# A change to a kernel

A Trainium2 kernel in Tile for eight cores. Each change is traced through the code before it is run; then its result is given, and at the end why.

## The inputs

From the reference program:

~~~python
kernel_name = 'mk_decoder_preln_d1_seqx_r8_f0275c'
~~~

The reference program's inputs, by name, type and shape, before any split over the cores:

~~~text
x: bfloat16 [8, 128, 256]
fside_S2_0: bfloat16 [128]
ctx_2048: bfloat16 [8, 128, 256]
L0_attn_Wq: bfloat16 [256, 256]
L0_attn_Wk: bfloat16 [256, 64]
L0_attn_Wv: bfloat16 [256, 64]
L0_attn_Wo: bfloat16 [256, 256]
L0_xattn_k: bfloat16 [16, 256]
L0_ffn_w1: bfloat16 [1024, 256]
L0_ffn_w2: bfloat16 [1024, 256]
L0_ffn_w3: bfloat16 [256, 1024]
~~~

## The kernel

This version passes the check below.

~~~python
import numpy as np
import ml_dtypes
import concourse.bass as bass
from concourse import mybir
from concourse.replica_groups import get_cc_xor_peer_info
BF = mybir.dt.bfloat16
F32 = mybir.dt.float32
I16 = mybir.dt.int16
ALU = mybir.AluOpType
ACTF = mybir.ActivationFunctionType
AX = mybir.AxisListType
ENG = mybir.EngineType
NPBF = ml_dtypes.bfloat16
CORES = ("core_a", "core_b", "hbm")
GROUPS = [list(range(8))]
EPS = 1e-5
NEG = -30000.0
WTOT = 1024 * 256
def input_shard_spec():
    return {
        "x": (CORES, None, None),
        "ctx_2048": (CORES, None, None),
        "L0_ffn_w1": (CORES, None),
        "L0_ffn_w2": (CORES, None),
        "L0_ffn_w3": (None, CORES),
    }
def _split3(v):
    v = np.asarray(v, np.float64)
    out = []
    for _ in range(3):
        p = v.astype(NPBF)
        out.append(p)
        v = v - p.astype(np.float64)
    return out
O_I, O_IQ, O_CA, O_CAT = 0, 128, 256, 384
N_A = 512
O_SEL, O_GB = 0, 240
N_B = 368
def _constants():
    a = np.zeros((128, N_A), NPBF)
    b = np.zeros((128, N_B), NPBF)
    eye = np.eye(128)
    a[:, O_I:O_I + 128] = eye
    a[:, O_IQ:O_IQ + 128] = 0.25 * eye
    q = np.arange(128)
    ca = np.where(q[None, :] > q[:, None], NEG, 0.0)
    a[:, O_CA:O_CA + 128] = ca
    a[:, O_CAT:O_CAT + 128] = ca.T
    p = np.arange(128)
    h2, j = p // 64, (p // 8) % 8
    for r in range(128):
        b[r, O_SEL + 112 + h2[r] * 8 + j[r]] = 1.0
    b[:, O_GB:O_GB + 128] = (p[:, None] // 8 == p[None, :] // 8)
    theta = 1.0 / np.float32(10000.0) ** (np.arange(8, dtype=np.float32) / np.float32(8))
    fr = np.outer(np.arange(128, dtype=np.float32), theta.astype(np.float32)).astype(np.float32)
    tab = np.concatenate([np.cos(fr), np.cos(fr), -np.sin(fr), np.sin(fr)], 1).astype(np.float32)
    slopes = 2.0 ** (-8.0 * np.arange(1, 17, dtype=np.float64) / 16)
    pos = np.arange(128.0)
    init = np.zeros((128, 20, 32), NPBF)
    for h in range(16):
        s3 = _split3(np.float64(slopes[h]))
        n3 = _split3(-slopes[h] * pos)
        for t in range(3):
            init[:, h, 16 + t] = np.float32(s3[t]) * 4.0
            init[:, h, 19 + t] = n3[t].astype(np.float32) * 4.0
    init[:, 16:, 16:19] = pos[:, None, None]
    init[:, 16:, 19:22] = 1.0
    return a, b, tab, init.reshape(128, 640)
def kernel(tc, ins, outs):
    with tc.manual_schedule(engines={ENG.PE, ENG.DVE, ENG.Activation, ENG.Pool, ENG.SP}):
        _body(tc, ins, outs)
def _body(tc, ins, outs):
    nc = tc.nc
    ins = {k: v[tuple(slice(None) for _ in v.shape)] for k, v in ins.items()}
    out = outs[0]
    x_d, ctx_d, skip_d, k_d = ins["x"], ins["ctx_2048"], ins["fside_S2_0"], ins["L0_xattn_k"]
    anp, bnp, tabnp, initnp = _constants()
    ca_d = nc.inline_tensor(anp, name="consts_first")
    cb_d = nc.inline_tensor(bnp, name="consts_second")
    tab_d = nc.inline_tensor(tabnp, name="rope_tables")
    init_d = nc.inline_tensor(initnp, name="qk_init")
    z_d = nc.inline_tensor(np.zeros((16, 128), NPBF), name="zero_pad")
    cr_d = nc.dram_tensor("ctx_regrouped", [16, 8, 256], BF)
    kpad_d = nc.dram_tensor("kpad", [16, 384], BF)
    V, S, T, G = nc.vector, nc.scalar, nc.tensor, nc.gpsimd
    SP = nc.sync
    with tc.sbuf_pool(name="sb", bufs=1) as sb, tc.psum_pool(name="ps", bufs=1) as psr, \
            tc.psum_pool(name="pw", bufs=1) as pw:
        def bank(i, dt=F32):
            return pw.tile([128, 512 if dt == F32 else 1024], dt, tag="b%d" % i, name="bank%d" % i)
        def new(name, shape, dt=BF):
            return sb.tile(shape, dt, name=name)
        rbank = psr.tile([128, 512], F32, name="resid")
        resid = rbank[:, 0:256]
        S.preload_act_table_set("natural_log_exp_and_others")
        xs = new("xs", [128, 256])
        ca = new("ca", [128, N_A])
        cb = new("cb", [128, N_B])
        wqkv = new("wqkv", [128, 2, 384])
        wraw = new("wraw", [128, 768])
        ctx = new("ctx", [128, 256])
        tab = new("tab", [128, 32], F32)
        skip = new("skip", [128, 1])
        wo = new("wo", [128, 2, 256])
        x1r = new("x1r", [128, 8, 256])
        toep = new("toep", [128, 16, 256])
        Ai = new("Ai", [128, 20, 32])
        Bi = new("Bi", [128, 20, 32])
        SP.dma_start(out=xs[:], in_=x_d[0])
        SP.dma_start(out=ca[:], in_=ca_d[:, :])
        SP.dma_start(out=wqkv[:, :, 256:320], in_=ins["L0_attn_Wk"].rearrange("(k p) n -> p k n", p=128))
        SP.dma_start(out=wqkv[:, :, 0:256], in_=ins["L0_attn_Wq"].rearrange("(k p) n -> p k n", p=128))
        SP.dma_start(out=Ai[:].rearrange("p h d -> p (h d)"), in_=init_d[:, :])
        SP.dma_start(out=ctx[:], in_=ctx_d[0])
        SP.dma_start(out=wraw[:, 0:256], in_=ins["L0_ffn_w1"])
        SP.dma_start(out=wraw[:, 256:512], in_=ins["L0_ffn_w2"])
        SP.dma_start(out=wraw[:, 512:768].rearrange("p (k f) -> p k f", k=2),
                     in_=ins["L0_ffn_w3"].rearrange("(k p) f -> p k f", p=128))
        SP.dma_start(out=wo[:], in_=ins["L0_attn_Wo"].rearrange("(k p) n -> p k n", p=128))
        G.dma_start(out=tab[:], in_=tab_d[:, :])
        G.dma_start(out=wqkv[:, :, 320:384], in_=ins["L0_attn_Wv"].rearrange("(k p) n -> p k n", p=128))
        G.dma_start(out=kpad_d[:, 0:128], in_=z_d[:, :])
        G.dma_start(out=kpad_d[:, 128:384], in_=k_d)
        cd, cr, kp = ctx_d[0], cr_d[:, :, :], kpad_d[:, :]
        G.dma_start(out=cr.rearrange("r a l -> a r l"), in_=cd.rearrange("(a r) l -> a r l", r=16))
        G.dma_start(out=cb[:], in_=cb_d[:, :])
        G.dma_start(out=skip[:], in_=skip_d.unsqueeze(1))
        SP.dma_start(out=toep[:], in_=bass.AP(kp.tensor, kp.offset + 1, [[1, 128], [384, 16], [1, 256]]))
        for h2 in range(2):
            src = bass.AP(cr.tensor, cr.offset + h2 * 8 * 2048, [[0, 8], [2048, 8], [1, 2048]])
            SP.dma_start(out=x1r[64 * h2:64 * h2 + 64].rearrange("p a l -> p (a l)"), in_=src)
        I_ = ca[:, O_I:O_I + 128]
        IQ = ca[:, O_IQ:O_IQ + 128]
        wz = new("wz", [128, 256])
        V.memset(wz[:].bitcast(F32), 0.0)
        epst = new("epst", [128, 1], F32)
        V.memset(epst[:], EPS)
        leps = new("leps", [128, 1], F32)
        V.memset(leps[:], float(np.log(EPS)))
        ones = new("ones", [128, 128], F32)
        V.memset(ones[:], 1.0)
        V.memset(Bi[:].rearrange("p h d -> p (h d)").bitcast(F32), 0.0)
        vext = new("vext", [128, 4, 17])
        V.memset(vext[:], 1.0)
        wmine_ = new("wmine", [128, 776], I16)
        V.memset(wmine_[:, 768:776].bitcast(F32), 0.0)
        wmine = wmine_[:].bitcast(BF)
        every = [new("every%d" % i, [128, (3, 4)[i], 256]) for i in range(2)]
        def spin(b, n, cols=256):
            for _ in range(n):
                T.matmul(b[:, 0:cols], lhsT=wz[:, 0:128], rhs=wz[:, 0:cols], start=True, stop=True)
        def rev(t):
            a = t[:]
            return bass.AP(a.tensor, a.offset + 127, [list(a.ap[0]), [128, 2], [-1, 128]])
        def blk2(a):
            return a.rearrange("p (b c) -> p b c", b=2)
        def g64(t):
            return t.rearrange("p (g d) -> p g d", d=64)
        def flat(t):
            return t.rearrange("p a b -> p (a b)")
        def stats(src, n):
            st = new("st" + n, [128, 6], F32)
            mv = new("mv" + n, [128, 2], F32)
            V.bn_stats(st[:], src)
            V.bn_aggr(mv[:], st[:])
            ln = new("ln" + n, [128, 1], F32)
            r = new("r" + n, [128, 1], F32)
            S.activation(ln[:], mv[:, 1:2], ACTF.Ln, bias=epst[:])
            S.activation(r[:], ln[:], ACTF.Exp, scale=-0.5)
            return mv, r, ln
        sB = [None] * 4
        def causal(b, o):
            T.matmul(b[:, :], lhsT=I_, rhs=ca[:, o:o + 128].unsqueeze(1).to_broadcast([128, 4, 128]),
                     start=True, stop=False, skip_group_check=True)
        dum = bank(6)
        spin(dum, 13)
        mv1, r1, _ = stats(xs[:], "1")
        xn = [new("xn%d" % kb, [128, 128]) for kb in range(2)]
        xnT = [new("xnT%d" % kb, [128, 128]) for kb in range(2)]
        for kb in range(2):
            V.tensor_scalar(xn[kb][:], xs[:, kb * 128:kb * 128 + 128], mv1[:, 0:1], None, ALU.subtract)
        for kb in range(2):
            pt = bank((4, 3)[kb], BF)
            T.transpose(pt[:, 0:128], xn[kb][:], I_)
            (V.tensor_copy, S.copy)[kb](xnT[kb][:], pt[:, 0:128])
        tabr = new("tabr", [128, 32], F32)
        V.tensor_scalar(tabr[:], tab[:], r1[:], None, ALU.mult)
        cosT, sinT = tabr[:, 0:16], tabr[:, 16:32]
        sB[0] = bank(0)
        causal(sB[0], O_CA)
        kvv = rbank[:, 256:384]
        qk = bank(5)
        for kb in range(2):
            T.matmul(kvv, lhsT=xnT[kb][:], rhs=wqkv[:, kb, 256:384],
                     start=(kb == 0), stop=(kb == 1))
        for kb in range(2):
            T.matmul(qk[:, 0:256], lhsT=xnT[kb][:], rhs=wqkv[:, kb, 0:256],
                     start=(kb == 0), stop=(kb == 1))
        def rope_b(h0, n, src):
            V.tensor_tensor(Bi[:, h0:h0 + n, 0:16].rearrange("p h (s d) -> p h s d", s=2),
                            bass.AP(src.tensor, src.offset + 8, [list(src.ap[0]), [16, n], [-8, 2], [1, 8]]),
                            sinT.rearrange("p (s d) -> p s d", s=2).unsqueeze(1).to_broadcast([128, n, 2, 8]), ALU.mult)
        def rope_a(h0, n, src):
            V.tensor_tensor(Ai[:, h0:h0 + n, 0:16], src.rearrange("p (h d) -> p h d", d=16),
                            cosT.unsqueeze(1).to_broadcast([128, n, 16]), ALU.mult)
        rope_b(16, 4, rbank[:, 256:320])
        rope_a(16, 4, rbank[:, 256:320])
        S.activation(vext[:, :, 0:16], rbank[:, 320:384].rearrange("p (g d) -> p g d", d=16), ACTF.Copy, scale=r1[:])
        rope_b(0, 16, qk[:, 0:256])
        rope_a(0, 8, qk[:, 0:128])
        rope_a(8, 8, qk[:, 128:256])
        ktp = [bank(4), bank(2)]
        for src in (Bi, Ai):
            for g in range(4):
                for h in range(4):
                    T.matmul(ktp[g // 2][32 * h:32 * h + 32, g % 2 * 128:g % 2 * 128 + 128], lhsT=src[:, 16 + g, :],
                             rhs=I_, start=(src is Bi and g % 2 == 0), stop=(src is Ai and g % 2 == 1),
                             skip_group_check=True)
        kTh = [new("kT%d" % i, [128, 2, 128]) for i in range(2)]
        qTh = [new("qT%d" % i, [128, 2, 128]) for i in range(2)]
        def qT(rows, g):
            return qTh[g // 2][rows, g % 2, :]
        def kTg(rows, g):
            return kTh[g // 2][rows, g % 2, :]
        S.copy(flat(kTh[0][:]), ktp[0][:, 0:256])
        V.tensor_copy(flat(kTh[1][:]), ktp[1][:, 0:256])
        ctxr = new("ctxr", [128, 256])
        G.tensor_copy(blk2(ctxr[:]), rev(ctx))
        qtp = [bank(6), bank(3)]
        for src in (Bi, Ai):
            for g in range(4):
                T.matmul(qtp[g // 2][:, g % 2 * 128:g % 2 * 128 + 128], lhsT=flat(src[:, 4 * g:4 * g + 4, :]), rhs=IQ,
                         start=(src is Bi and g % 2 == 0), stop=(src is Ai and g % 2 == 1), skip_group_check=True)
        for h in (1, 3, 2):
            sB[h] = bank((0, 1, 2, 5)[h])
            causal(sB[h], O_CA)
        V.tensor_copy(flat(qTh[0][:]), qtp[0][:, 0:256])
        S.copy(flat(qTh[1][:]), qtp[1][:, 0:256])
        wsum = wmine_[:].bitcast(F32)[:, 384:387]
        V.tensor_reduce(wsum[:, 0:1], wraw[:, 0:256], AX.X, ALU.add, apply_absolute_value=True)
        def qk_mm(dst, heads, a, b_, last):
            for g in range(4):
                for h in heads:
                    rows = slice(32 * h, 32 * h + 32)
                    T.matmul(dst[h][:, g * 128:g * 128 + 128], lhsT=a(rows, g), rhs=b_(rows, g),
                             start=False, stop=(last and g == 3), skip_group_check=True)
        negmax = new("negmax", [128, 16])
        pT = new("pT", [128, 16, 128])
        on = new("on", [128, 256])
        rec = new("rec", [128, 16], F32)
        def rowmax(h):
            V.tensor_reduce(negmax[:, h * 4:h * 4 + 4], sB[h][:, :].rearrange("p (h k) -> p h k", h=4),
                            AX.X, ALU.max, negate=True)
        tB = [None] * 4
        def t_causal(h, b):
            tB[h] = bank(b)
            causal(tB[h], O_CAT)
        def sub_max(h):
            for g in range(4):
                T.matmul(tB[h][:, g * 128:g * 128 + 128],
                         lhsT=negmax[:, h * 4 + g:h * 4 + g + 1].to_broadcast([128, 128]), rhs=I_,
                         start=False, stop=(g == 3), skip_group_check=True)
            S.activation(flat(pT[:, h * 4:h * 4 + 4, :]), tB[h][:, :], ACTF.Exp)
        oB = {}
        def oview(h):
            bk = (1, 1, 5, 3)[h]
            if bk not in oB:
                oB[bk] = bank(bk)
            return oB[bk][:, 0:272].rearrange("p (h e) -> p h e", e=17)
        def pv(h):
            for g in range(4):
                T.matmul(oview(h)[:, 4 * h + g, :], lhsT=pT[:, h * 4 + g, :], rhs=vext[:, g, :], start=True, stop=True)
        def norm(h0, n):
            ov = oview(h0)[:, 4 * h0:4 * h0 + 4 * n, :]
            rv = rec[:, 4 * h0:4 * h0 + 4 * n]
            V.reciprocal(rv, ov[:, :, 16:17].rearrange("p h e -> p (h e)"))
            V.tensor_tensor(on[:].rearrange("p (g h d) -> p h g d", h=4, d=16)[:, h0:h0 + n],
                            ov[:, :, 0:16].rearrange("p (h g) d -> p h g d", g=4),
                            rv.rearrange("p (h g) -> p h g", g=4).unsqueeze(3).to_broadcast([128, n, 4, 16]), ALU.mult)
        qk_mm(sB, range(4), qT, kTg, True)
        ctp = rbank[:, 384:512].bitcast(BF)
        for b in range(2):
            T.transpose(ctp[:, b * 128:b * 128 + 128], ctxr[:, b * 128:b * 128 + 128], I_)
        x2e = new("x2e", [128, 2, 16, 8, 8])
        x2s = new("x2s", [128, 256])
        S.copy(x2s[:], ctp[:, 0:256])
        for b in range(2):
            G.tensor_copy(x2e[:, b].rearrange("p h j i -> p (h j) i"),
                          x2s[:, b * 128:b * 128 + 128].unsqueeze(2).to_broadcast([128, 128, 8]))
        skf = new("skf", [128, 1], F32)
        G.tensor_copy(skf[:], skip[:])
        xsk = new("xsk", [128, 256])
        G.tensor_scalar(xsk[:], ctxr[:], skf[:], None, ALU.mult)
        for h in range(4):
            rowmax(h)
        V.tensor_reduce(wsum[:, 1:3], wraw[:, 256:768].rearrange("p (t f) -> p t f", t=2), AX.X, ALU.add,
                        apply_absolute_value=True)
        t_causal(0, 4)
        t_causal(1, 3)
        qk_mm(tB, (0, 1), kTg, qT, False)
        t_causal(2, 6)
        sub_max(0)
        t_causal(3, 0)
        qk_mm(tB, (2, 3), kTg, qT, False)
        sub_max(1)
        sub_max(2)
        pv(0)
        sub_max(3)
        pv(1)
        norm(0, 2)
        pv(2)
        norm(2, 1)
        wp = bank(2, BF)
        for i in range(6):
            T.transpose(wp[:, i * 128:i * 128 + 128], wraw[:, i * 128:i * 128 + 128], I_)
        S.activation(wmine[:, 0:768], wp[:, 0:768], ACTF.Sign)
        pv(3)
        T.matmul(resid, lhsT=I_, rhs=xs[:], start=True, stop=False, skip_group_check=True)
        norm(3, 1)
        onT = [new("onT%d" % kb, [128, 128]) for kb in range(2)]
        for kb in range(2):
            pt2 = bank((4, 6)[kb], BF)
            T.transpose(pt2[:, 0:128], on[:, kb * 128:kb * 128 + 128], I_)
            (V.tensor_copy, S.copy)[kb](onT[kb][:], pt2[:, 0:128])
        for kb in range(2):
            T.matmul(resid, lhsT=onT[kb][:], rhs=wo[:, kb, :], start=False, stop=(kb == 1), skip_group_check=True)
        wall_ = new("wall", [128, 8, 776], I16)
        wall = wall_[:].bitcast(BF)
        with tc.collective(replica_groups=GROUPS, shared_outs=[wall_[:]], sems=1) as cc:
            (recv,) = cc.sems
            inc = cc.remote_dma_broadcast_einops(wall_[:], wmine_[:], remote_sem=recv, repeat="R p f -> S p R f")
            cc.wait_inc(recv, inc, acquire=[wall_[:]])
        for i in range(2):
            G.memset(every[i][:], 0.0)
        dum2 = bank(4)
        spin(dum2, 11)
        mv2, r2, _ = stats(resid, "2")
        vn = [new("vn%d" % b, [128, 128]) for b in range(2)]
        def rev1(t):
            a = t[:]
            return bass.AP(a.tensor, a.offset + 127, [list(a.ap[0]), [-1, 128]])
        vc = [new("vc%d" % b, [128, 128], F32) for b in range(2)]
        for b in range(2):
            V.tensor_scalar(vc[b][:], resid[:, 128 * b:128 * b + 128], mv2[:, 0:1], None, ALU.subtract)
        for b in range(2):
            V.tensor_scalar(rev1(vn[b]), vc[b][:], r2[:], None, ALU.mult)
        vT = [new("vT%d" % b, [128, 128]) for b in range(2)]
        for b in range(2):
            pt3 = bank((2, 3)[b], BF)
            T.transpose(pt3[:, 0:128], vn[b][:], I_)
            (V.tensor_copy, S.copy)[b](vT[b][:], pt3[:, 0:128])
        g = new("g", [128, 256])
        for b in range(2):
            G.tensor_tensor(g[:, b * 128:b * 128 + 128], vn[b][:], xsk[:, b * 128:b * 128 + 128], ALU.mult)
        gp = bank(4)
        T.matmul(blk2(gp[:, 0:256]), lhsT=cb[:, O_GB:O_GB + 128], rhs=rev(g), start=True, stop=True)
        gs = new("gs", [128, 256], F32)
        S.copy(gs[:], gp[:, 0:256])
        gx = new("gx", [128, 256])
        G.tensor_tensor(gx[:], gs[:], ctx[:], ALU.mult)
        kv = new("kv", [128, 2, 16, 64])
        zz = new("zz", [128, 8, 256])
        def make_kv(h0, n, bs=(0, 1)):
            for b in bs:
                V.tensor_tensor(
                    kv[:, b, h0:h0 + n, :].rearrange("p h (j i) -> p h j i", j=8),
                    x2e[:, b, h0:h0 + n],
                    vT[b][:, 8 * h0:8 * h0 + 8 * n].rearrange("p (h i) -> p h i", i=8).unsqueeze(2).to_broadcast([128, n, 8, 8]),
                    ALU.mult)
        yB = [None] * 4
        def conv(c, b):
            yB[c] = bank(b)
            for pr in range(2):
                for lo, kb in ((0, 0), (128, 1)):
                    for h2 in range(2):
                        h = 4 * c + 2 * pr + h2
                        T.matmul(yB[c][64 * h2:64 * h2 + 64, pr * 256 + lo:pr * 256 + 256], lhsT=kv[:, kb, h, :],
                                 rhs=toep[:, h, 0:256 - lo], start=(kb == 0 and pr == 0), stop=(kb == 1 and pr == 1),
                                 skip_group_check=True)
        def zmul(c):
            V.tensor_tensor(flat(zz[:, 2 * c:2 * c + 2, :]), yB[c][:, :], flat(x1r[:, 2 * c:2 * c + 2, :]), ALU.mult)
        def zsum(c):
            for pr in (2 * c, 2 * c + 1):
                T.matmul(resid, lhsT=cb[:, O_SEL + 112 - 16 * pr:O_SEL + 240 - 16 * pr], rhs=zz[:, pr, :],
                         start=False, stop=False, skip_group_check=True)
        make_kv(0, 4, (0,))
        make_kv(4, 4, (0,))
        make_kv(0, 4, (1,))
        conv(0, 5)
        ys = new("ys", [128, 512], F32)
        S.copy(ys[:], yB[0][:, :])
        G.tensor_tensor(flat(zz[:, 0:2, :]), ys[:], flat(x1r[:, 0:2, :]), ALU.mult)
        make_kv(4, 4, (1,))
        conv(1, 6)
        make_kv(8, 8)
        zmul(1)
        conv(2, 0)
        conv(3, 1)
        zsum(1)
        zmul(2)
        T.matmul(resid, lhsT=I_, rhs=gx[:], start=False, stop=False, skip_group_check=True)
        for i in range(2):
            V.tensor_tensor(zz[:, 6 + i, :], yB[3][:, 256 * i:256 * i + 256], x1r[:, 6 + i, :], ALU.mult)
        zsum(2)
        zsum(0)
        zsum(3)
        wtot = new("wtot", [128, 3], F32)
        V.tensor_reduce(wtot[:], wall_[:].bitcast(F32)[:, :, 384:387].rearrange("p r t -> p t r"), AX.X, ALU.add)
        scp = bank(4)
        T.matmul(scp[:, 0:3], lhsT=ones[:], rhs=wtot[:], start=True, stop=True)
        dum3 = bank(5)
        spin(dum3, 18)
        sc = new("sc", [128, 3], F32)
        sc2r = new("sc2r", [128, 1], F32)
        sc3r = new("sc3r", [128, 2], F32)
        st = new("st3", [128, 6], F32)
        mv3 = new("mv3", [128, 2], F32)
        V.bn_stats(st[:], resid)
        V.tensor_scalar(sc[:], scp[:, 0:3], 1.0 / WTOT, None, ALU.mult)
        V.bn_aggr(mv3[:], st[:])
        V.tensor_scalar(sc2r[:], sc[:, 1:2], 127.0 / EPS, 1e-30, ALU.mult, ALU.max)
        ln3 = new("ln3", [128, 1], F32)
        r3 = new("r3", [128, 1], F32)
        er = new("er", [128, 1], F32)
        S.activation(ln3[:], mv3[:, 1:2], ACTF.Ln, bias=epst[:])
        S.activation(er[:], ln3[:], ACTF.Exp, scale=0.5, bias=leps[:])
        S.activation(r3[:], ln3[:], ACTF.Exp, scale=-0.5)
        junk = new("junk", [128, 1], F32)
        S.activation(junk[:], er[:], ACTF.Silu)
        c3 = new("c3", [128, 256], F32)
        V.tensor_scalar(c3[:], resid, mv3[:, 0:1], 127.0, ALU.subtract, ALU.mult)
        am = new("am", [128, 4], F32)
        V.tensor_reduce(am[:], g64(c3[:]), AX.X, ALU.max, apply_absolute_value=True)
        G.tensor_scalar(sc3r[:, 0:1], sc[:, 2:3], sc[:, 1:2], 1.0 / 127.0, ALU.mult, ALU.mult)
        G.tensor_scalar(sc3r[:, 1:2], sc[:, 2:3], EPS / 127.0, None, ALU.mult)
        sx = new("sx", [128, 4], F32)
        V.tensor_scalar(sx[:], am[:], 1.0 / 127.0, er[:], ALU.mult, ALU.max)
        fx = new("fx", [128, 4], F32)
        V.reciprocal(fx[:], sx[:])
        sdx = new("sdx", [128, 4], F32)
        V.tensor_scalar(sdx[:], sx[:], r3[:], 1.0 / 127.0, ALU.mult, ALU.mult)
        qi = [new("qi%d" % b, [128, 128], I16) for b in range(2)]
        qd = [new("qd%d" % b, [128, 128]) for b in range(2)]
        qdT = [new("qdT%d" % b, [128, 128]) for b in range(2)]
        for kb in range(2):
            c, gr = slice(kb * 128, kb * 128 + 128), slice(2 * kb, 2 * kb + 2)
            V.tensor_tensor(g64(qi[kb][:]), g64(c3[:, c]), fx[:, gr].unsqueeze(2).to_broadcast([128, 2, 64]), ALU.mult)
        for kb in range(2):
            gr = slice(2 * kb, 2 * kb + 2)
            V.tensor_tensor(g64(qd[kb][:]), g64(qi[kb][:]), sdx[:, gr].unsqueeze(2).to_broadcast([128, 2, 64]), ALU.mult)
            pt4 = bank((2, 6)[kb], BF)
            T.transpose(pt4[:, 0:128], qd[kb][:], I_)
            (S.copy, V.tensor_copy)[kb](qdT[kb][:], pt4[:, 0:128])
        e2 = new("e2", [128, 1], F32)
        V.reciprocal(e2[:], sc2r[:])
        parts = ((0, 256), (256, 256), (512, 512))
        aB = [bank(i) for i in (0, 5, 3)]
        bB = [bank(i) for i in (1, 6, 4)]
        hh = new("hh", [128, 1024], F32)
        sas = {}
        hi = [new("hi%d" % q, [128, 256], I16) for q in range(4)]
        hd = [new("hd%d" % q, [128, 256]) for q in range(4)]
        ah = new("ah", [128, 16], F32)
        sh = new("sh", [128, 16], F32)
        sd = new("sd", [128, 16], F32)
        fh = new("fh", [128, 16], F32)
        for c, (o, n) in enumerate(parts):
            for i, pB in enumerate((aB[c], bB[c])):
                for kb in range(2):
                    T.matmul(pB[:, 0:n], lhsT=qdT[kb][:],
                             rhs=wall[:, o // 128:(o + n) // 128, i * 256 + kb * 128:i * 256 + kb * 128 + 128],
                             start=(kb == 0), stop=(kb == 1))
        def silu(c):
            n = parts[c][1]
            sas[c] = new("sa%d" % c, [128, n], F32)
            S.activation(sas[c][:], aB[c][:, 0:n], ACTF.Silu, scale=sc[:, 0:1])
        def gate(c):
            o, n = parts[c]
            V.tensor_tensor(hh[:, o:o + n], bB[c][:, 0:n], sas[c][:], ALU.mult)
        def amax(o, n):
            V.tensor_reduce(ah[:, o // 64:(o + n) // 64], g64(hh[:, o:o + n]), AX.X, ALU.max, apply_absolute_value=True)
        def scale1(o, n):
            gr = slice(o // 64, (o + n) // 64)
            V.tensor_scalar(sh[:, gr], ah[:, gr], 1.0 / 127.0, e2[:], ALU.mult, ALU.max)
        def scale2(o, n):
            gr = slice(o // 64, (o + n) // 64)
            V.reciprocal(fh[:, gr], sh[:, gr])
        def dscale(o, n, e=G):
            gr = slice(o // 64, (o + n) // 64)
            e.tensor_scalar(sd[:, gr], ah[:, gr], sc3r[:, 0:1], sc3r[:, 1:2], ALU.mult, ALU.max)
        def grp(f, q):
            return f[:, 4 * q:4 * q + 4].unsqueeze(2).to_broadcast([128, 4, 64])
        def quant(e, q):
            e.tensor_tensor(g64(hi[q][:]), g64(hh[:, 256 * q:256 * q + 256]), grp(fh, q), ALU.mult)
        def dequant(e, q):
            e.tensor_tensor(g64(hd[q][:]), g64(hi[q][:]), grp(sd, q), ALU.mult)
        hqT = [[new("hqT%d%d" % (q, i), [128, 128]) for i in range(2)] for q in range(4)]
        def turn(q, bk, eng):
            hp = {}
            for i in range(2):
                if bk[i] not in hp:
                    hp[bk[i]] = bank(bk[i], BF)
                T.transpose(hp[bk[i]][:, i * 128:i * 128 + 128], hd[q][:, i * 128:i * 128 + 128], I_)
            for i in range(2):
                (S.copy if eng[i] is S else V.tensor_copy)(hqT[q][i][:], hp[bk[i]][:, i * 128:i * 128 + 128])
        def ffn2(q, last):
            for i in range(2):
                T.matmul(resid, lhsT=hqT[q][i][:], rhs=wall[:, 2 * q + i, 512:768], start=False,
                         stop=(last and i == 1), skip_group_check=True)
        for c in range(3):
            silu(c)
        gate(0)
        gate(1)
        amax(0, 512)
        dscale(0, 512)
        gate(2)
        scale1(0, 512)
        wz2 = new("wz2", [128, 2])
        G.memset(wz2[:].bitcast(F32), 0.0)
        amax(512, 256)
        scale2(0, 512)
        for i in range(4):
            S.activation(hi[1][:, 64 * i:64 * i + 64], hh[:, 256 + 64 * i:320 + 64 * i], ACTF.Copy, scale=fh[:, 4 + i:5 + i])
        quant(G, 0)
        amax(768, 256)
        scale1(512, 512)
        dscale(512, 512, V)
        dequant(G, 0)
        scale2(512, 512)
        dequant(G, 1)
        quant(V, 2)
        quant(V, 3)
        dequant(V, 2)
        dequant(V, 3)
        sp = bank(0)
        for _ in range(14):
            T.matmul(sp[:, 0:256], lhsT=wz[:, 0:128], rhs=wz2[:].unsqueeze(1).to_broadcast([128, 128, 2]),
                     start=True, stop=True)
        turn(0, (2, 2), (S, S))
        turn(1, (5, 5), (S, S))
        turn(2, (1, 1), (V, V))
        ffn2(0, False)
        turn(3, (6, 4), (S, V))
        ffn2(1, False)
        ffn2(2, False)
        ffn2(3, True)
        yo_ = new("yo", [128, 256])
        S.copy(yo_[:], resid)
        def route(arm, r):
            return get_cc_xor_peer_info(arm.logical - arm.logical % 8 + r, r, node_id_4=arm.node_id_4)
        first, n_of = (1, 4), (3, 4)
        SP.dma_start(out=out[0], in_=yo_[:])
        with tc.collective(replica_groups=GROUPS, shared_outs=[every[i][:] for i in range(2)], sems=2) as cc:
            for arm in tc.SwitchCoreId([ENG.Pool]):
                me = arm.logical % 8
                if me == 0:
                    cc.wait_entry_barrier(synchronizes=[every[i][:] for i in range(2)])
                    for i in range(2):
                        inc = sum(route(arm, first[i] + r).peer_dma_mask.bit_count() for r in range(n_of[i]))
                        cc.wait_inc(cc.sems[i], inc, acquire=[every[i][:]])
                else:
                    i = me // 4
                    to = route(arm, me)
                    cc.remote_dma(every[i][:, me - first[i], :], yo_[:], remote_sem=cc.sems[i], pid=to.peer_pid,
                                  routing_id=to.peer_routing_id, dma_engine_mask=to.peer_dma_mask)
        for i in range(2):
            SP.dma_start(out=out[first[i]:first[i] + n_of[i]].rearrange("r p f -> p r f"), in_=every[i][:])
~~~

## The check

Each version is built for the chip and then run in the instruction-level simulator with its race detector on. The run must end, and the outputs must be finite and agree with the reference within bounds. A version can fail by a data race, a semaphore race, a deadlock, NaN or inf, wrong values, a read of memory that it has not written, or a refusal by the build. The simulator fills memory that was never written with NaN and refuses most reads of bytes that still belong to an earlier tile. Tile gives a tile its slot at its first write; tiles of one tag take their slots in the order in which the code first writes them, while other ready work may be reordered; a deadlock over slots is found when the kernel is built.

## Change 1, to the kernel above

~~~diff
--- before.py
+++ after.py
@@ -32,8 +32,8 @@
         out.append(p)
         v = v - p.astype(np.float64)
     return out
-O_I, O_IQ, O_CA, O_CAT = 0, 128, 256, 384
-N_A = 512
+O_I, O_IQ, O_LO, O_HI, O_CAT = 0, 128, 256, 320, 448
+N_A = 576
 O_SEL, O_GB = 0, 240
 N_B = 368
 def _constants():
@@ -44,7 +44,8 @@
     a[:, O_IQ:O_IQ + 128] = 0.25 * eye
     q = np.arange(128)
     ca = np.where(q[None, :] > q[:, None], NEG, 0.0)
-    a[:, O_CA:O_CA + 128] = ca
+    a[:, O_LO:O_LO + 64] = np.tile(ca[0:64, 0:64], (2, 1))
+    a[:, O_HI:O_HI + 128] = np.tile(ca[64:128], (2, 1))
     a[:, O_CAT:O_CAT + 128] = ca.T
     p = np.arange(128)
     h2, j = p // 64, (p // 8) % 8
@@ -168,12 +169,24 @@
             S.activation(ln[:], mv[:, 1:2], ACTF.Ln, bias=epst[:])
             S.activation(r[:], ln[:], ACTF.Exp, scale=-0.5)
             return mv, r, ln
-        sB = [None] * 4
-        def causal(b, o):
-            T.matmul(b[:, :], lhsT=I_, rhs=ca[:, o:o + 128].unsqueeze(1).to_broadcast([128, 4, 128]),
-                     start=True, stop=False, skip_group_check=True)
+        def causal(b, o, c0=0, n=4, w=128, start=True):
+            T.matmul(b[:, c0:c0 + n * w], lhsT=I_, rhs=ca[:, o:o + w].unsqueeze(1).to_broadcast([128, n, w]),
+                     start=start, stop=False, skip_group_check=True)
+        SEGS = (((True, 0, 4, 0, 0), (False, 0, 2, 256, 8)),
+                ((False, 2, 2, 0, 10), (True, 4, 4, 256, 4)),
+                ((False, 4, 2, 0, 12), (False, 6, 2, 256, 14)))
+        sB = [None] * 3
+        def s_causal(i):
+            sB[i] = bank(i)
+            for lo, p0, n, c0, _ in SEGS[i]:
+                causal(sB[i], O_LO if lo else O_HI, c0, n, 64 if lo else 128, c0 == 0)
+        tB = [None] * 4
+        def t_causal(h, b):
+            tB[h] = bank(b)
+            causal(tB[h], O_CAT)
         dum = bank(6)
-        spin(dum, 13)
+        spin(dum, 11)
+        s_causal(1)
         mv1, r1, _ = stats(xs[:], "1")
         xn = [new("xn%d" % kb, [128, 128]) for kb in range(2)]
         xnT = [new("xnT%d" % kb, [128, 128]) for kb in range(2)]
@@ -186,8 +199,7 @@
         tabr = new("tabr", [128, 32], F32)
         V.tensor_scalar(tabr[:], tab[:], r1[:], None, ALU.mult)
         cosT, sinT = tabr[:, 0:16], tabr[:, 16:32]
-        sB[0] = bank(0)
-        causal(sB[0], O_CA)
+        s_causal(0)
         kvv = rbank[:, 256:384]
         qk = bank(5)
         for kb in range(2):
@@ -231,39 +243,50 @@
             for g in range(4):
                 T.matmul(qtp[g // 2][:, g % 2 * 128:g % 2 * 128 + 128], lhsT=flat(src[:, 4 * g:4 * g + 4, :]), rhs=IQ,
                          start=(src is Bi and g % 2 == 0), stop=(src is Ai and g % 2 == 1), skip_group_check=True)
-        for h in (1, 3, 2):
-            sB[h] = bank((0, 1, 2, 5)[h])
-            causal(sB[h], O_CA)
+        ctp = rbank[:, 384:512].bitcast(BF)
+        for b in range(2):
+            T.transpose(ctp[:, b * 128:b * 128 + 128], ctxr[:, b * 128:b * 128 + 128], I_)
+        t_causal(0, 4)
+        t_causal(3, 5)
         V.tensor_copy(flat(qTh[0][:]), qtp[0][:, 0:256])
         S.copy(flat(qTh[1][:]), qtp[1][:, 0:256])
-        wsum = wmine_[:].bitcast(F32)[:, 384:387]
-        V.tensor_reduce(wsum[:, 0:1], wraw[:, 0:256], AX.X, ALU.add, apply_absolute_value=True)
-        def qk_mm(dst, heads, a, b_, last):
+        def qk_s(i):
+            for lo, p0, n, c0, _ in SEGS[i]:
+                w = 64 if lo else 128
+                qs = slice(0, 64) if lo else slice(64, 128)
+                for gx in range(2):
+                    for P in range(p0, p0 + n):
+                        rows = slice(32 * (P // 2), 32 * (P // 2) + 32)
+                        c, gr = c0 + (P - p0) * w, 2 * (P % 2) + gx
+                        T.matmul(sB[i][64 * gx:64 * gx + 64, c:c + w], lhsT=qT(rows, gr)[:, qs],
+                                 rhs=kTg(rows, gr)[:, 0:w], start=False,
+                                 stop=(gx == 1 and c + w == 512), skip_group_check=True)
+        def qk_t(heads):
             for g in range(4):
                 for h in heads:
                     rows = slice(32 * h, 32 * h + 32)
-                    T.matmul(dst[h][:, g * 128:g * 128 + 128], lhsT=a(rows, g), rhs=b_(rows, g),
-                             start=False, stop=(last and g == 3), skip_group_check=True)
+                    T.matmul(tB[h][:, g * 128:g * 128 + 128], lhsT=kTg(rows, g), rhs=qT(rows, g),
+                             start=False, stop=False, skip_group_check=True)
         negmax = new("negmax", [128, 16])
         pT = new("pT", [128, 16, 128])
         on = new("on", [128, 256])
         rec = new("rec", [128, 16], F32)
-        def rowmax(h):
-            V.tensor_reduce(negmax[:, h * 4:h * 4 + 4], sB[h][:, :].rearrange("p (h k) -> p h k", h=4),
+        def rowmax(i, k):
+            lo, p0, n, c0, nc0 = SEGS[i][k]
+            V.tensor_reduce(negmax[:, nc0:nc0 + n], sB[i][:, c0:c0 + 256].rearrange("p (h k) -> p h k", h=n),
                             AX.X, ALU.max, negate=True)
-        tB = [None] * 4
-        def t_causal(h, b):
-            tB[h] = bank(b)
-            causal(tB[h], O_CAT)
         def sub_max(h):
-            for g in range(4):
-                T.matmul(tB[h][:, g * 128:g * 128 + 128],
-                         lhsT=negmax[:, h * 4 + g:h * 4 + g + 1].to_broadcast([128, 128]), rhs=I_,
-                         start=False, stop=(g == 3), skip_group_check=True)
+            for gp in range(2):
+                dst = tB[h][:, gp * 256:gp * 256 + 256].rearrange("p (x q) -> p x q", x=2)
+                for half in range(2):
+                    c = 8 * half + 2 * h + gp
+                    T.matmul(dst[:, :, 64 * half:64 * half + 64], lhsT=negmax[:, c:c + 1].to_broadcast([128, 128]),
+                             rhs=I_.rearrange("p (x q) -> p x q", x=2), start=False, stop=(gp == 1 and half == 1),
+                             skip_group_check=True)
             S.activation(flat(pT[:, h * 4:h * 4 + 4, :]), tB[h][:, :], ACTF.Exp)
         oB = {}
         def oview(h):
-            bk = (1, 1, 5, 3)[h]
+            bk = (1, 1, 0, 3)[h]
             if bk not in oB:
                 oB[bk] = bank(bk)
             return oB[bk][:, 0:272].rearrange("p (h e) -> p h e", e=17)
@@ -277,10 +300,9 @@
             V.tensor_tensor(on[:].rearrange("p (g h d) -> p h g d", h=4, d=16)[:, h0:h0 + n],
                             ov[:, :, 0:16].rearrange("p (h g) d -> p h g d", g=4),
                             rv.rearrange("p (h g) -> p h g", g=4).unsqueeze(3).to_broadcast([128, n, 4, 16]), ALU.mult)
-        qk_mm(sB, range(4), qT, kTg, True)
-        ctp = rbank[:, 384:512].bitcast(BF)
-        for b in range(2):
-            T.transpose(ctp[:, b * 128:b * 128 + 128], ctxr[:, b * 128:b * 128 + 128], I_)
+        qk_s(0)
+        s_causal(2)
+        qk_s(1)
         x2e = new("x2e", [128, 2, 16, 8, 8])
         x2s = new("x2s", [128, 256])
         S.copy(x2s[:], ctp[:, 0:256])
@@ -291,28 +313,31 @@
         G.tensor_copy(skf[:], skip[:])
         xsk = new("xsk", [128, 256])
         G.tensor_scalar(xsk[:], ctxr[:], skf[:], None, ALU.mult)
-        for h in range(4):
-            rowmax(h)
-        V.tensor_reduce(wsum[:, 1:3], wraw[:, 256:768].rearrange("p (t f) -> p t f", t=2), AX.X, ALU.add,
-                        apply_absolute_value=True)
-        t_causal(0, 4)
+        wsum = wmine_[:].bitcast(F32)[:, 384:387]
+        wabs = new("wabs", [128, 256])
+        for t in range(2):
+            S.activation(wabs[:], wraw[:, 256 * t:256 * t + 256], ACTF.Abs, accum_out=wsum[:, t:t + 1])
+        for i in range(3):
+            for k in range(2):
+                rowmax(i, k)
+        V.tensor_reduce(wsum[:, 2:3], wraw[:, 512:768], AX.X, ALU.add, apply_absolute_value=True)
+        qk_t((0,))
+        sub_max(0)
+        qk_s(2)
         t_causal(1, 3)
-        qk_mm(tB, (0, 1), kTg, qT, False)
         t_causal(2, 6)
-        sub_max(0)
-        t_causal(3, 0)
-        qk_mm(tB, (2, 3), kTg, qT, False)
+        qk_t((1, 2, 3))
         sub_max(1)
+        pv(0)
         sub_max(2)
-        pv(0)
+        pv(1)
         sub_max(3)
-        pv(1)
+        wp = bank(2, BF)
+        for i in range(6):
+            T.transpose(wp[:, i * 128:i * 128 + 128], wraw[:, i * 128:i * 128 + 128], I_)
         norm(0, 2)
         pv(2)
         norm(2, 1)
-        wp = bank(2, BF)
-        for i in range(6):
-            T.transpose(wp[:, i * 128:i * 128 + 128], wraw[:, i * 128:i * 128 + 128], I_)
         S.activation(wmine[:, 0:768], wp[:, 0:768], ACTF.Sign)
         pv(3)
         T.matmul(resid, lhsT=I_, rhs=xs[:], start=True, stop=False, skip_group_check=True)
~~~

### Trace

1. The diff, hunk by hunk.
- Constants: `O_CA` is split into `O_LO` (64 columns) and `O_HI` (128 columns). `O_CAT` moves to 448 and `N_A` becomes 576.
- `causal` gains column, count, width and start arguments. `SEGS` packs the scores into three banks (0, 1, 2) in place of four. `s_causal(1)` moves to the front and `s_causal(0)` replaces the old first mask.
- The `ctp` transposes move ahead of the score matmuls. `t_causal(0, 4)` and `t_causal(3, 5)` move up.
- `qk_mm` becomes `qk_s` (64-row outputs into `sB[i]`) and `qk_t` (`tB[h]`).
- `rowmax` and `sub_max` index `negmax` as lower half 0..7, upper half 8..15. `oview(2)` moves from bank 5 to bank 0.
- `wsum` columns 0 and 1 come from ScalarE `accum_out`. `qk_s(2)` stands after the `rowmax` loop. `wp` moves earlier.

2. Constants. 448 + 128 = 576 fits `N_A`. `np.tile(ca[0:64, 0:64], (2, 1))` has shape [128, 64] and `np.tile(ca[64:128], (2, 1))` has shape [128, 128]. No remaining line names `O_CA`, and `ca` is allocated with `N_A`. These offsets agree.

3. Masks in the banks.
- For bank 1, the first call covers columns 0..255 (`O_HI`, n=2, w=128, start=True). The second covers 256..511 (`O_LO`, n=4, w=64, start=False).
- The Trainium skill's PSUM page says that `first_mm` clears the bits of the whole bank on the written quadrants, and that a later matmul without it overwrites where a bit is clear. Columns 256..511 are therefore overwritten by the mask.
- Bank 0 has its low segment first, 4 × 64 = 256, then the high one at 256. Bank 2 has two high segments of 256. All 512 columns are masked once, and each `c0 == 0` gives one start per bank.

4. Is the `negmax` indexing consistent?
- `qk_s` puts group `2 * (P % 2) + gx` of head `P // 2` at partitions 64·gx.
- `sub_max` takes c = 8·half + 2h + gp, which is P = 2h + gp. Output element (x, q) receives `negmax[64x + q, c]` and lands in column 256gp + 128x + 64half + q, which is group 2gp + x at query 64half + q.
- First case: h=0, gp=0 uses columns 0 and 8, from `SEGS[0]`. Middle: h=2, gp=0 uses 4 and 12, from `SEGS[1]` and `SEGS[2]`. Last: h=3, gp=1 uses 7 and 15. The mapping is right.

5. Does `rowmax(2, k)` see the scores?
- In code order `for i in range(3): for k in range(2): rowmax(i, k)` precedes `qk_s(2)`. Dependencies follow the traced order, so the read comes after `s_causal(2)` alone and `qk_s(2)` waits for it.
- Columns 12..15 then hold minus the largest mask entry. Every upper row has an unmasked key 0, so that is zero.
- `sub_max(2)` and `sub_max(3)` subtract nothing for queries 64..127 of heads 2 and 3. Softmax does not change under a per-row constant, since `norm` divides by the sum from the ones column of `vext`. The exponent sees raw scores: normalised projections divided by 4, plus a nonpositive ALiBi term. Overflow would need scores near 88, which nothing printed suggests.
- The order defeats the maximum, but it should leave the values acceptable. The bytes read were written by the mask.

6. Can slots deadlock?
- b0 goes `sB[0]` then `oB`, after `rowmax(0, ·)` has been issued. b1 goes `sB[1]` then `oB`.
- b2 goes `ktp[1]`, `sB[2]`, `wp`, with `qk_s(2)` before `wp`. b3 goes `qtp[1]`, `tB[1]`, then `oB` at `pv(3)`, after `sub_max(1)`.
- b4 and b5 take `tB[0]` and `tB[3]` after `ktp[0]` and `qk`. b6 takes `tB[2]` after `qtp[0]`.
- Each predecessor's last access is issued earlier in the code, so no cycle appears.

7. The moved transposes. `ctxr` is written by `G.tensor_copy` above them. The transposes clear bits in `rbank`, but `kvv` has finished accumulating and `resid` starts later with `start=True`. Reads of `rbank` by other engines are serialised per bank by dependencies on the same tile.

8. `accum_out=wsum[:, t:t + 1]` is an fp32 SBUF view, and `wabs` is rewritten by the same engine with tracked order. The ScalarE page lists abs as filler in every set. `wsum[:, 2:3]` is still written by VectorE before the broadcast. This closes.

9. Which row tiles write which bank in `qk_s`?
- The operands are `lhsT=qT(rows, gr)[:, qs]` and `rhs=kTg(rows, gr)[:, 0:w]`, with `rows = slice(32 * (P // 2), ...)`. K is 32, so the row tile is P // 2. The output is `sB[i][64 * gx:64 * gx + 64, c:c + w]`.
- First trips, i=0, gx=0, low: P=0 and 1 use row tile 0, columns 0..63 and 64..127. P=2 and 3 use row tile 32, columns 128..191 and 192..255. All four write bank 0, partitions 0..63.
- Middle, i=1, low segment: P=4 and 5 use row tile 64, P=6 and 7 row tile 96, all in bank 1, columns 256..511.
- Last, i=2: P=4 and 5 (row tile 64), then P=6 and 7 (row tile 96), all in bank 2.

10. Does anything order P=1 against P=2?
- They are neighbours on the tensor queue with different row groups and the same column tile. The TensorE page says such tiles run concurrently, starts about 4 ns apart; a 64-column stream lasts longer than that.
- In-order completion does not separate their writes in time.
- The PSUM page says different row tiles may not write one bank at once, that software must separate them, and that disjoint columns do not help: a collision is raised at four or more fp32 columns per matmul. Here there are 64 or 128.
- Dependency tracking gives two TensorE instructions queue order only, which is insufficient across row tiles. No intervening instruction or wait stands between them.

11. Did the old code have this pattern? `qk_mm` used `dst[h]` with rows 32h, so each row tile had its own bank. `qk_t` keeps that form with `tB[h]`. The fault is particular to `qk_s`; the packing into three banks merges two or three row tiles per bank.

12. Weighing. The late `qk_s(2)` loses a maximum but probably does no numerical harm. The unordered writes from row tiles 0 and 32 into bank 0, partitions 0..63, occur at the first `qk_s(0)` on every schedule, because the queue order is fixed. The forecast is a PSUM bank conflict there. The remaining doubt is whether the detector models concurrent row tiles; if it does not, the version would likely pass.

Verdict before the run: it fails with a data race (chance of passing: 27 in 100).

### Result

The version failed with a data race.

~~~text
concourse.bass_interp.WorkerRaceCondition: Worker process crashed during simulation: 1 (exit code 1), 2 (exit code 1), 3 (exit code 1), 4 (exit code 1), 5 (exit code 1), 6 (exit code 1), 7 (exit code 1), 8 (exit code 1)
Worker 1 raised bass_rust.PsumBankConflict: PSUM bank conflict (core 0): PE WRITE(bank0_192) and the earlier PE WRITE(bank0_192) both use PSUM bank 5, partitions 0-31, and nothing orders them: the earlier instruction is PE instruction #134 and engine PE is only synchronized with PE instructions through #122. PSUM collision: two Tensor Engine matmuls from different row tiles (stationary operands at SBUF partitions 0 and 32, tiling mode 32x64) write the same PSUM bank quadrant (partitions 0-63 and 0-63) without ordering. The PE array runs different row tiles of one tiling mode concurrently; on t [cut]
Prior Instruction I-271 :  PE Matmult out=[dt.float32@bank0_192_set+64:[[512, 64], [1, 64]]] in=[dt.bfloat16@kT1_241_set:[[256, 32], [1, 64]], dt.bfloat16@qT1_243_set:[[256, 32], [1, 64]]] start_tensor_calc=False stop_tensor_calc=False tile_size=(32, 64) tile_position=(0, 0) ldweights=False  layer=timed_kernel
Current Instruction I-272 :  PE Matmult out=[dt.float32@bank0_192_set+128:[[512, 64], [1, 64]]] in=[dt.bfloat16@kT0_240_set+8192:[[256, 32], [1, 64]], dt.bfloat16@qT0_242_set+8192:[[256, 32], [1, 64]]] start_tensor_calc=False stop_tensor_calc=False tile_size=(32, 64) tile_position=(32, 0) ldweights=False  layer=timed_kernel
Prior Instruction Traceback:
File "kernel.py", line 72, in kernel
_body(tc, ins, outs)
File "kernel.py", line 303, in _body
qk_s(0)
File "kernel.py", line 261, in qk_s
T.matmul(sB[i][64 * gx:64 * gx + 64, c:c + w], lhsT=qT(rows, gr)[:, qs],
~~~

## Trying a fix

Steps 9 and 10 found this fault: I-271 is P=1 at row tile 0, I-272 is P=2 at row tile 32, both 32x64 writes to `bank0`, partitions 0-63. A repair must give each head's row tile its own score bank; bank 3 is free then. The same packing in `SEGS[1]` and `SEGS[2]` is mended too.

~~~diff
--- before.py
+++ after.py
@@ -173,8 +173,6 @@
             T.matmul(b[:, c0:c0 + n * w], lhsT=I_, rhs=ca[:, o:o + w].unsqueeze(1).to_broadcast([128, n, w]),
                      start=start, stop=False, skip_group_check=True)
-        SEGS = (((True, 0, 4, 0, 0), (False, 0, 2, 256, 8)),
-                ((False, 2, 2, 0, 10), (True, 4, 4, 256, 4)),
-                ((False, 4, 2, 0, 12), (False, 6, 2, 256, 14)))
-        sB = [None] * 3
+        SEGS = tuple(((True, 2 * i, 2, 0, 2 * i), (False, 2 * i, 2, 128, 8 + 2 * i)) for i in range(4))
+        sB = [None] * 4
         def s_causal(i):
             sB[i] = bank(i)
@@ -261,5 +259,5 @@
                         T.matmul(sB[i][64 * gx:64 * gx + 64, c:c + w], lhsT=qT(rows, gr)[:, qs],
                                  rhs=kTg(rows, gr)[:, 0:w], start=False,
-                                 stop=(gx == 1 and c + w == 512), skip_group_check=True)
+                                 stop=(gx == 1 and c + w == 384), skip_group_check=True)
         def qk_t(heads):
             for g in range(4):
@@ -274,5 +272,6 @@
         def rowmax(i, k):
             lo, p0, n, c0, nc0 = SEGS[i][k]
-            V.tensor_reduce(negmax[:, nc0:nc0 + n], sB[i][:, c0:c0 + 256].rearrange("p (h k) -> p h k", h=n),
+            w = 64 if lo else 128
+            V.tensor_reduce(negmax[:, nc0:nc0 + n], sB[i][:, c0:c0 + n * w].rearrange("p (h k) -> p h k", h=n),
                             AX.X, ALU.max, negate=True)
         def sub_max(h):
@@ -303,5 +302,8 @@
         qk_s(0)
         s_causal(2)
+        s_causal(3)
         qk_s(1)
+        qk_s(2)
+        qk_s(3)
         x2e = new("x2e", [128, 2, 16, 8, 8])
         x2s = new("x2s", [128, 256])
@@ -318,5 +320,5 @@
         for t in range(2):
             S.activation(wabs[:], wraw[:, 256 * t:256 * t + 256], ACTF.Abs, accum_out=wsum[:, t:t + 1])
-        for i in range(3):
+        for i in range(4):
             for k in range(2):
                 rowmax(i, k)
@@ -324,5 +326,4 @@
         qk_t((0,))
         sub_max(0)
-        qk_s(2)
         t_causal(1, 3)
         t_causal(2, 6)
~~~

Each score bank now receives one head's row tile, 128 low plus 256 high columns, so no two row tiles share a bank. Bank 3 goes `qtp[1]`, `sB[3]`, `tB[1]`, `oB`, each use ending in code before the next begins, and all scores precede their `rowmax`. The remaining risk is a fault hidden behind the first, such as `accum_out` into `wsum` or the half-width columns; none is seen in the code, so passing is likely. Chance of passing: 84 in 100.

The patched version was refused by the build.

~~~text
(TensorTensor: I-655)Source Kernel "test_kernel:timed_kernel"File "kernel.py",line 520 [ERROR] [NCC_EBIR028] Integer TensorTensor operation mult requires matching dtypes for all operands, got in0=float32 in1=float32 out=int16 - All operands of an integer TensorTensor operation on Pool must have the same dtype. Shift operations are the exception where in1 (shift amount) must be uint32.
~~~

### A second try, on top of the first

The bank conflict is not reported again. The message is a build refusal of I-655 at line 520, the `e.tensor_tensor` in `quant`. Only `quant(G, 0)` puts it on Pool: `hh` and `fh` are float32 and `hi[0]` is int16, the in0, in1 and out that the message lists. Neither change 1 nor the first patch touches this call, which also stands in the version given as passing; nothing printed shows why it was accepted there. A repair can take the mixed-dtype multiply off Pool. `quant(V, 2)` already does that form on VectorE. `dequant(G, 0)` and `dequant(G, 1)` also mix an int16 input with float32 on Pool and likely meet the same rule, so they move too.

~~~diff
--- before.py
+++ after.py
@@ -548,11 +548,11 @@
         for i in range(4):
             S.activation(hi[1][:, 64 * i:64 * i + 64], hh[:, 256 + 64 * i:320 + 64 * i], ACTF.Copy, scale=fh[:, 4 + i:5 + i])
-        quant(G, 0)
+        quant(V, 0)
         amax(768, 256)
         scale1(512, 512)
         dscale(512, 512, V)
-        dequant(G, 0)
+        dequant(V, 0)
         scale2(512, 512)
-        dequant(G, 1)
+        dequant(V, 1)
         quant(V, 2)
         quant(V, 3)
~~~

Every integer multiply now runs on VectorE, in the form that `quant(V, 2)` and `dequant(V, 2)` already use. `fh`, `sd` and `hi[1]` are each produced earlier in code, so the moved calls wait only on issued work and close no cycle. Remaining Pool arithmetic has floating-point operands. The risk is a further refusal or a numeric fault not yet reached, since it is not shown which stages of the check the score repair has passed. Chance of passing: 80 in 100.

The patched version passed the check.

The bank conflict is gone and the build refusal is cleared. The patch cures both, though the patched version was not run on a chip. It gives up the three-bank packing, the late `qk_s(2)` beside `sub_max(0)`, and Pool's quantising and dequantising multiplies; Pool still computes the scales in `dscale(0, 512)`. The first try's "must" is too strict: a bank per row tile is one repair, and an order between the writes of different row tiles would be another. No run tested the moved dequants or the score order alone. "Every integer multiply now runs on VectorE" is false: `S.activation(hi[1]...)` scales into int16 on ScalarE.

## Why change 1 failed

Rule: two TensorE writes from different row tiles of one tiling mode into one PSUM bank and quadrant need an order that the queue does not give. The Trainium skill's PSUM page states it. Before the change, `dst[h]` gave each head's row tile a bank of its own.

The second message gives another rule: an integer TensorTensor on Pool needs one dtype for all its operands, shifts excepted.

A chip would be harmed by the first fault too: the PSUM page measured error 1004 for such pairs at four or more fp32 columns per matmul, and these write 64.

The trace in hindsight. The forecast was right. Steps 9 and 10 decided it, and step 11 rightly found the pattern new. The result settles step 12's doubt: the detector does model concurrent row tiles. Step 5's fault, `rowmax(2, k)` traced before `qk_s(2)`, is real in the order of the code. Its view that no overflow follows rested on a guess about score size, and no run reached it. The patched version lacks that fault, because all four `qk_s` calls stand before every `rowmax`. The trace did not look at `quant(G, 0)`, which the change left alone and the build later refused.

To carry over. When matmuls with K below 128 are placed in PSUM banks, list the row tile (operand start partition), bank and output quadrants of each, and compare every pair that only the queue orders, neighbours or not. Different row tiles of one tiling mode sharing a bank quadrant need ordering, even at disjoint columns.
